# A change to a kernel

A Trainium2 kernel in raw Bass for eight cores. Each change is traced through the code before it is run; then its result is given, and at the end why.

## The kernel

This version passes the check below. Parts that the changes do not touch are left out, as marked.

~~~python
import math
import numpy as np
import ml_dtypes
import concourse.bass as bass
import concourse.mybir as mybir
from concourse.bass_utils import run_bass_kernel_spmd
F32 = mybir.dt.float32
BF16 = mybir.dt.bfloat16
I32 = mybir.dt.int32
AF = mybir.ActivationFunctionType
ALU = mybir.AluOpType
AX = mybir.AxisListType
S = 2048
DM = 2048
H = 16
NOPE = 128
RD = 64
VD = 128
QL = 768
KVL = 512
HID = 5632
NQ = 1024
NT = 16
SCALE = float(1.0 / math.sqrt(192.0))
LN_EPS = 1e-5
RMS_EPS = 1e-6
MAGIC = 8388608.0
# ... lines 28 to 36 stand in the diff
LOOK = 3
ROOT_BITS = float(0x1FBD1DF5)
C_HI = 6.28125
C_MID = float(np.float32(2 * np.pi - C_HI))
C_LO = float(np.float64(2 * np.pi) - np.float64(C_HI) - np.float64(np.float32(C_MID)))
INV2PI = float(1.0 / (2 * np.pi))
LOG1E4_32 = float(np.log(10000.0) / 32.0)
class Count:
    def __init__(self, nc, name, table):
        self.guard = nc.semaphore(name)
        self.h = self.guard.__enter__()
        self.name, self.table, self.n = name, table, 0
    def up(self, *key, by=1):
        self.n += by
        self.table[(self.name,) + key] = self.n
        return self.h, by
    def dma(self, *key):
        return self.up(*key, by=16)
    def also(self, *key):
        self.table[(self.name,) + key] = self.n
    def at(self, *key):
        return self.h, self.table.get((self.name,) + key, 1)
    def now(self):
        return self.h, self.n
class Alloc:
# ... lines 62 to 74 left out
    def ps(self, name, shape, dt=F32):
        return self.put(name, self.nc.psum_tensor("%s__%d" % (name, self.k), shape, dt))
    def free(self, *names):
        for name in sorted(names, key=lambda n: -self.order[n]):
            self.guards.pop(name).__exit__(None, None, None)
            self.order.pop(name)
class Mem:
    pass
def dram(nc):
# ... lines 84 to 86 left out
    d.x_own = inp("x_own", [NQ, DM])
    d.x_oth = inp("x_oth", [NQ, DM])
# ... lines 89 to 98 left out
    d.w_o = inp("w_o", [H * VD, DM])
    d.wg = inp("wg", [NH, 128, DM], I32)
    d.s_gate_t = inp("s_gate_t", [128, NH])
    d.wu = inp("wu", [NH, 128, DM], I32)
    d.s_up_t = inp("s_up_t", [128, NH])
    d.wd = inp("wd", [4, 11, 128, 2048], I32)
    d.s_down_b = inp("s_down_b", [128, DM])
    d.y_out = nc.dram_tensor("y", [NQ, DM], F32, kind="ExternalOutput").ap()
    d.x1_scr = nc.dram_tensor("x1_scr", [NQ, DM], F32, kind="Internal").ap()
    return d
def memory(nc):
    al, m = Alloc(nc), Mem()
    m.al = al
    sb, ps = al.sb, al.ps
    def at(name, shape, dt, kb):
        return nc.alloc_sbuf_tensor_at(name, shape, dt, offset=BASE + int(kb * 1024))
# ... lines 115 to 120 left out
    m.sgate_c = sb("sgate_c", [128, NH], F32)
    m.sup_c = sb("sup_c", [128, NH], F32)
# ... lines 123 to 133 left out
    m.bnd = sb("bnd", [16, NQ], BF16)
    m.kvn = [sb("kvn%d" % i, [128, KVL + RD], BF16) for i in range(2)]
    m.x = [at("x%d" % i, [128, DM], F32, 8 * i if i < 4 else 140 + 8 * (i - 4)) for i in range(6)]
    m.ta, m.tk, m.t1, m.t2 = [at("trig%d" % i, [128, NT, 32], F32, 32 + 2 * i) for i in range(4)]
# ... lines 138 to 142 left out
    m.wo_sb = at("wo_sb", [128, 16, DM], BF16, 0)
    m.kvT = at("kvT", [128, 4, S], BF16, 64)
    m.kpe = at("kpe", [65, S], BF16, 80)
    m.cqT = at("cqT", [128, 6, NQ], BF16, 84)
    m.cos = at("cos", [128, NT, 32], F32, 96)
    m.sin = at("sin", [128, NT, 32], F32, 98)
    m.wcq = at("wcq", [128, 16, QL], BF16, 100)
    m.wq = [at("wq%d" % i, [128, 6, 1024], BF16, 100 + 12 * i) for i in range(3)]
    m.wuv = at("wuv", [128, 4, H * VD], BF16, 124)
    m.h = [at("h%d" % i, [128, DM], BF16, 164 + 4 * i) for i in range(2)]
    m.hT = [at("hT%d" % i, [128, 16, 128], BF16, 172 + 4 * i) for i in range(2)]
    m.gkv = at("gkv", [128, KVL], F32, 198)
    m.wkvr = at("wkvr", [128, 16, KVL + RD], BF16, 180)
    m.qa = at("qa", [128, 32, 32], F32, 152)
    m.qb = at("qb", [128, 32, 32], F32, 156)
    m.qr = [at("qr%d" % i, [128, H, 2, 32], BF16, 160 + 2 * i) for i in range(2)]
    m.qrs = [at("qrs%d" % i, [128, H, RD], BF16, 164 + 2 * i) for i in range(2)]
    m.qsq = [at("qsq%d" % i, [128, 512], BF16, 96 + 2 * i) for i in range(2)]
    m.q = at("q", [128, H, NQ], BF16, 136)
    m.qpe = at("qpe", [65, H, NQ], BF16, 168)
    m.kno = [at("kno%d" % i, [128, S], BF16, 84 + 4 * i) for i in range(KRING)]
    m.p = [at("p%d" % i, [128, 512], BF16, 108 + i) for i in range(4)]
    m.rec = [at("rec%d" % i, [128, 512], F32, 112 + 2 * i) for i in range(2)]
    m.ksq = at("ksq", [128, S], BF16, 116)
    m.kpe_sq = at("kpe_sq", [64, S], BF16, 120)
# ... lines 168 to 182 stand in the diff
    m.ps_cq = ps("ps_cq", [128, 1024])
    m.ps_t = ps("ps_t", [128, 8, 128], BF16)
    al.free("ps_t", "ps_cq", "ps_v1", "ps_v0", "ps_kv", "ps_h")
    m.ps_nq = ps("ps_nq", [128, 1024])
    m.ps_q = [ps("ps_q%d" % i, [128, 512]) for i in range(2)]
    m.ps_qp = ps("ps_qp", [128, 32, 32])
    m.ps_qt = ps("ps_qt", [64, 16, 128], BF16)
    al.free("ps_qt", "ps_qp")
    m.ps_q += [ps("ps_q%d" % i, [128, 512]) for i in (2, 3)]
    m.ps_k = [ps("ps_k%d" % i, [128, 512]) for i in range(2)]
    al.free("ps_k1", "ps_k0", "ps_q3", "ps_q2", "ps_q1", "ps_q0", "ps_nq")
    m.ps_s = [ps("ps_s%d" % i, [128, 512]) for i in range(3)]
    m.ps_cx = [ps("ps_cx%d" % i, [128, 512]) for i in range(2)]
    m.ps_sm = [ps("ps_sm%d" % i, [128, 512]) for i in range(2)]
    m.ps_f = ps("ps_f", [128, 512])
    al.free("ps_f", "ps_sm1", "ps_sm0", "ps_cx1", "ps_cx0", "ps_s2", "ps_s1", "ps_s0")
# ... lines 199 to 209 stand in the diff
    def __init__(self, nc, table):
        self.every = []
        def c(name):
            self.every.append(Count(nc, name, table))
            return self.every[-1]
        self.pe, self.dve, self.act, self.pool = c("pe_done"), c("dve_done"), c("act_done"), c("pool_done")
        self.pos_in, self.gkv_in, self.small = c("pos_in"), c("gkv_in"), c("small_in")
        self.x_in = [c("x_in%d" % i) for i in range(6)]
        self.xr_in = [c("xr_in%d" % i) for i in range(2)]
        self.wkvr_in = [c("wkvr_in%d" % i) for i in range(4)]
        self.wcq_in = [c("wcq_in%d" % i) for i in range(4)]
        self.wuv_in = c("wuv_in")
        self.wq_in = [c("wq_in%d" % i) for i in range(3)]
        self.wuk_in = [c("wuk_in%d" % i) for i in range(2)]
        self.bound_in = c("bound_in")
        self.wo_in = [c("wo_in%d" % i) for i in range(16)]
        self.x1_out = [c("x1_out0"), c("x1_out1")]
        self.stg_in = [c("stg_in%d" % i) for i in range(STG)]
        self.s_down_in = c("s_down_in")
        self.x1_in = [c("x1_in%d" % i) for i in range(4)]
        self.y_out = [c("y_out%d" % i) for i in range(4)]
    def leave(self):
# ... lines 232 to 263 left out
def sync_program(e, d, m, s):
    def rows(n):
        src = d.x_oth if n < 8 else d.x_own
        e.dma_start(out=m.x[x_slot(n)][:, :], in_=src[(n % 8) * 128:(n % 8 + 1) * 128, :]).then_inc(*s.x_in[x_slot(n)].dma(n))
    rows(0)
    e.dma_start(out=m.pos[:, :], in_=d.pos).then_inc(*s.pos_in.dma("positions"))
    rows(1)
    e.dma_start(out=m.gkv[:, :], in_=d.g_kv_b).then_inc(*s.gkv_in.dma("g kv"))
    for n in range(2, NT):
        if 4 <= n < 8:
            e.wait_ge(*s.act.at("h", n - 4))
        elif n >= 10:
            e.wait_ge(*s.act.at("h", n - 2))
        rows(n)
        if n == 5:
            for out_t, in_t in ((m.second[:, :], d.second), (m.gq[:, :], d.g_q_b),
                                (m.sgate_c[:, :], d.s_gate_t), (m.sup_c[:, :], d.s_up_t)):
                e.dma_start(out=out_t, in_=in_t).then_inc(*s.small.dma("constants"))
    for h in range(H):
        e.wait_ge(*s.dve.at("bound", h))
        e.dma_start(out=m.qpe[64:65, h, :], in_=m.bnd[h:h + 1, :]).then_inc(*s.bound_in.dma(h))
    sync_second(e, d, m, s)
def gpsimd_program(e, d, m, s):
# ... lines 287 to 293 left out
    for i in range(4):
        e.dma_start(out=m.wkvr[:, 4 * i:4 * i + 4, :], in_=d.w_kvr[:, 4 * i:4 * i + 4, :]).then_inc(*s.wkvr_in[i].dma("kvr"))
    e.wait_ge(*s.pe.at("kv", 0))
    for i in range(4):
        e.dma_start(out=m.wcq[:, 4 * i:4 * i + 4, :], in_=d.w_cq[:, 4 * i:4 * i + 4, :]).then_inc(*s.wcq_in[i].dma("cq"))
    e.wait_ge(*s.pe.at("kv", 5))
    e.dma_start(out=m.wuv[:, :, :], in_=d.w_uv).then_inc(*s.wuv_in.dma("uv"))
    e.wait_ge(*s.pe.at("projected", NT - 1))
    e.dma_start(out=m.wq[0][:, :, :], in_=d.w_uq_pe).then_inc(*s.wq_in[0].dma("pe"))
    e.dma_start(out=m.wq[1][:, :, :], in_=d.w_uq_no[0, :, :, :]).then_inc(*s.wq_in[1].dma("no", 0))
    e.wait_ge(*s.pe.at("v", 63))
    e.dma_start(out=m.wq[2][:, :, :], in_=d.w_uq_no[1, :, :, :]).then_inc(*s.wq_in[2].dma("no", 1))
    qa = m.qa[:, :, :].rearrange("p (h two) f -> p h two f", two=2)
    qb = m.qb[:, :, :].rearrange("p (h two) f -> p h two f", two=2)
    for t in range(8):
        b = t % 2
        e.wait_ge(*s.dve.at("q products", t))
        if t >= 2:
            e.wait_ge(*s.pe.at("q turned", t - 2))
            e.wait_ge(*s.act.at("q pe squares", t - 2))
        e.tensor_tensor(m.qr[b][:, :, 0, :], qa[:, :, 0, :], qb[:, :, 1, :], ALU.subtract).then_inc(*pool.up("q lower", t))
        e.tensor_tensor(m.qr[b][:, :, 1, :], qa[:, :, 1, :], qb[:, :, 0, :], ALU.add).then_inc(*pool.up("q rotated", t))
    e.wait_ge(*s.pe.at("q pe", 7))
    for g in range(2):
        e.dma_start(out=m.wuk[g][:, :, :], in_=d.w_uk[g, :, :, :]).then_inc(*s.wuk_in[g].dma(g))
    def key_squares(h, n):
# ... lines 320 to 322 left out
        sl = slice(n * 512, (n + 1) * 512)
        e.tensor_tensor(m.ksq[:, sl], m.kno[h % KRING][:, sl], m.kno[h % KRING][:, sl], ALU.mult).then_inc(*pool.up("k squares", h, n))
# ... lines 325 to 327 left out
    for i in range(NU + 2):
        if i < NU and is_masked(i):
            a0 = start_of(i)
            e.wait_ge(*s.act.at("exp", i))
            e.tensor_tensor(m.p[i % 4][:, a0:a0 + 64], m.p[i % 4][:, a0:a0 + 64], m.mask[:, :], ALU.mult).then_inc(*pool.up("masked", i))
        if i >= 4 and key_step(i - 4) is not None:
            key_squares(head_of(i - 4) + LOOK, key_step(i - 4))
        if i >= 2 and (i - 2) % UNITS == 20:
            h = head_of(i - 2)
            if h:
                e.wait_ge(*s.pe.at("values", h * UNITS - 1))
                e.dma_start(out=m.wo_sb[:, h - 1, :], in_=d.w_o[(h - 1) * 128:h * 128, :]).then_inc(*s.wo_in[h - 1].dma("o"))
            if h in (3 - LOOK, 7 - LOOK):
                g = 2 if h == 3 - LOOK else 3
                e.wait_ge(*s.pe.at("k", 4 * g - 5, 3))
                e.dma_start(out=m.wuk[g % 2][:, :, :], in_=d.w_uk[g, :, :, :]).then_inc(*s.wuk_in[g % 2].dma(g))
    e.wait_ge(*s.pe.at("values", NU - 1))
    e.dma_start(out=m.wo_sb[:, H - 1, :], in_=d.w_o[(H - 1) * 128:H * 128, :]).then_inc(*s.wo_in[H - 1].dma("o"))
    gpsimd_second(e, d, m, s)
def tensor_program(t, d, m, s):
    pe = s.pe
    def turn(n):
# ... lines 350 to 355 left out
        for c in range(16):
            i = t.transpose(m.ps_h[:, c, :], m.h[n % 2][:, c * 128:(c + 1) * 128], m.iden[:, :])
            if c in (7, 15):
                i.then_inc(*pe.up("turned", n, c // 8))
# ... lines 360 to 384 left out
    def turn_kv(n):
# ... lines 386 to 389 left out
        elif n:
# ... lines 391 to 393 left out
        t.transpose(m.ps_t[0:64, 4, :], m.kvn[n % 2][:, KVL:KVL + RD], m.iden[:, :]).then_inc(*pe.up("kv turned", n))
    def turn_cq(n):
# ... lines 396 to 399 left out
        i.then_inc(*pe.up("cq turned", n))
    def values(pair, part):
# ... lines 402 to 404 left out
        kc = 2 * pair + part
# ... lines 406 to 438 left out
    def rotated_part(n):
# ... lines 440 to 446 left out
        for c in range(6):
            for half in range(2):
                i = t.matmul(qp[:, half * 512:(half + 1) * 512], m.cqT[:, c, n * 128:(n + 1) * 128],
                             m.wq[0][:, c, half * 512:(half + 1) * 512], start=(c == 0), stop=(c == 5))
        i.then_inc(*pe.up("q pe", n))
    def turn_queries(n):
# ... lines 453 to 458 left out
        i.then_inc(*pe.up("q turned", n))
    def query_head(h):
        if h % 8 == 0:
            t.wait_ge(*s.wq_in[1 + h // 8].at("no", h // 8))
        for n in range(2):
            j = 2 * h + n
            if h < 8:
                if h:
                    t.wait_ge(*(s.act if n else s.dve).at("q", j - 2))
                elif n:
                    t.wait_ge(*s.dve.at("v", 62))
            elif h < 10:
# ... lines 471 to 503 left out
    def key_norms(h, n, out):
        t.wait_ge(*s.pool.at("k squares", h, n))
        t.wait_ge(*s.act.at("k pe squares"))
        sl = slice(n * 512, (n + 1) * 512)
# ... lines 508 to 531 left out
    for i in range(NU + 2):
        if i < NU:
# ... lines 534 to 538 left out
            elif i == 2:
# ... lines 540 to 549 left out
        if n is not None:
            if n:
                t.wait_ge(*s.act.at("k", hk, n - 1))
            elif h:
# ... lines 554 to 569 left out
def vector_program(v, d, m, s):
    dve = s.dve
    def after():
        v.wait_ge(*dve.now())
# ... lines 574 to 578 left out
    after()
# ... lines 580 to 584 left out
    for n in range(NT):
        v.tensor_scalar(m.ta[:, n, :], m.invf[:, :], m.pos[:, n:n + 1], None, ALU.mult).then_inc(*dve.up("angle"))
    after()
    v.tensor_scalar(m.tk[:, :, :], m.ta[:, :, :], INV2PI, None, ALU.mult).then_inc(*dve.up("turns"))
    after()
    v.tensor_scalar(m.tk[:, :, :], m.tk[:, :, :], MAGIC, None, ALU.add).then_inc(*dve.up("turns up"))
    after()
    v.tensor_scalar(m.tk[:, :, :], m.tk[:, :, :], -MAGIC, None, ALU.add).then_inc(*dve.up("turns whole"))
    for part in (C_HI, C_MID, C_LO):
        after()
        v.tensor_scalar(m.t1[:, :, :], m.tk[:, :, :], part, None, ALU.mult).then_inc(*dve.up("part"))
        after()
        v.tensor_sub(m.ta[:, :, :], m.ta[:, :, :], m.t1[:, :, :]).then_inc(*dve.up("reduced"))
    v.wait_ge(*s.act.at("sine"))
    v.tensor_mul(m.t1[:, :, :], m.tk[:, :, :], m.tk[:, :, :]).then_inc(*dve.up("sine squared"))
    def stats(n):
# ... lines 601 to 606 left out
        after()
# ... lines 608 to 610 left out
        after()
        v.tensor_scalar(st[:, 28:29], st[:, 24:25], st[:, 27:28], -1.0, ALU.mult, ALU.mult).then_inc(*dve.up("shift", n))
    def turned_left(n):
        v.wait_ge(*s.pe.at("turned", n, 0))
# ... lines 615 to 617 left out
    def kv_rows(n):
# ... lines 619 to 621 left out
        after()
        if n >= 2:
            v.wait_ge(*s.pe.at("kv turned", n - 2))
        v.scalar_tensor_tensor(m.kvn[n % 2][:, 0:KVL], kv_bank(m, n)[:, :], rs[:, 4:5], m.gkv[:, :],
                               ALU.mult, ALU.mult).then_inc(*dve.up("kv", n))
    def rotate_key(n):
        v.wait_ge(*(s.act.at("cq dev", n) if n >= 8 else s.pe.at("projected", n)))
        kr = m.ps_cq[:, QL:QL + RD].rearrange("p (two f) -> p two f", two=2)
        v.tensor_tensor(m.ra[:, 0:2, :], kr, m.cos[:, n, :].unsqueeze(1).to_broadcast([128, 2, 32]), ALU.mult).then_inc(*dve.up("k cos", n))
        v.tensor_tensor(m.ra[:, 2:4, :], kr, m.sin[:, n, :].unsqueeze(1).to_broadcast([128, 2, 32]), ALU.mult).then_inc(*dve.up("k sin", n))
        after()
        v.tensor_sub(m.kvn[n % 2][:, KVL:KVL + 32], m.ra[:, 0, :], m.ra[:, 3, :]).then_inc(*dve.up("k lower", n))
        v.tensor_add(m.kvn[n % 2][:, KVL + 32:KVL + 64], m.ra[:, 1, :], m.ra[:, 2, :]).then_inc(*dve.up("k rotated", n))
    def cq_rows(n):
        rs = m.rs[n % 2]
        v.reciprocal(rs[:, 5:6], rs[:, 3:4]).then_inc(*dve.up("cq rdev", n))
        after()
        if n >= 10:
            v.wait_ge(*s.pe.at("cq turned", n - 2))
        v.scalar_tensor_tensor(m.cqn[n % 2][:, :], m.ps_cq[:, 0:QL], rs[:, 5:6], m.gq[:, :],
                               ALU.mult, ALU.mult).then_inc(*dve.up("cq", n))
    def cq_columns(n):
        v.wait_ge(*s.pe.at("cq turned", n))
# ... lines 645 to 654 left out
    v.tensor_mul(m.tk[:, :, :], m.tk[:, :, :], m.t2[:, :, :]).then_inc(*dve.up("half sine"))
    after()
    v.tensor_scalar(m.tk[:, :, :], m.tk[:, :, :], 2.0, None, ALU.mult).then_inc(*dve.up("sine 2"))
    v.tensor_scalar(m.t2[:, :, :], m.t1[:, :, :], -2.0, 1.0, ALU.mult, ALU.add).then_inc(*dve.up("cosine 2"))
    after()
    v.tensor_mul(m.t1[:, :, :], m.tk[:, :, :], m.t2[:, :, :]).then_inc(*dve.up("half sine 4"))
    after()
    v.tensor_mul(m.t2[:, :, :], m.tk[:, :, :], m.tk[:, :, :]).then_inc(*dve.up("sine 2 squared"))
    after()
    v.tensor_scalar(m.sin[:, :, :], m.t1[:, :, :], 2.0, None, ALU.mult).then_inc(*dve.up("sin"))
    v.tensor_scalar(m.cos[:, :, :], m.t2[:, :, :], -2.0, 1.0, ALU.mult, ALU.add).then_inc(*dve.up("cos"))
    for n in range(8):
# ... lines 667 to 672 left out
        if n == 7:
            v.wait_ge(*s.small.at("constants"))
            v.tensor_scalar(m.mask[64:128, :], m.mdif[64:128, :], 0.0, m.second[64:128, 0:1], ALU.mult, ALU.add).then_inc(*dve.up("mask"))
# ... lines 676 to 702 left out
    def query_sums(n):
        v.wait_ge(*s.act.at("q pe squares", n))
        v.reduce_sum(m.qsf[:, n % 2, :], m.qrs[n % 2][:, :, :], AX.X).then_inc(*dve.up("q pe sums of", n))
        after()
# ... lines 707 to 710 left out
    for n in range(8):
# ... lines 712 to 714 left out
        v.tensor_tensor(m.qa[:, :, :], m.ps_qp[:, :, :], m.cos[:, 8 + n, :].unsqueeze(1).to_broadcast([128, 32, 32]),
                        ALU.mult).then_inc(*dve.up("q cos", n))
        v.tensor_tensor(m.qb[:, :, :], m.ps_qp[:, :, :], m.sin[:, 8 + n, :].unsqueeze(1).to_broadcast([128, 32, 32]),
                        ALU.mult).then_inc(*dve.up("q products", n))
# ... lines 719 to 724 left out
    def key_rows(h, n, ps):
        v.wait_ge(*s.pe.at("k", h, n))
        v.tensor_copy(m.kno[h % KRING][:, n * 512:(n + 1) * 512], ps).then_inc(*dve.up("k", h, n))
    def key_max(h, n, ps):
        v.wait_ge(*s.pe.at("k norms", h, n))
        v.reduce_max(m.kmx[:, n:n + 1], ps, AX.X).then_inc(*dve.up("k max", h, n))
    def bound(h):
        k2, z, r, w = m.kmx[:, 16:17], m.kmx[:, 17:18], m.kmx[:, 18:19], m.kmx[:, 19:20]
        after()
        v.reduce_max(k2, m.kmx[:, 0:4], AX.X).then_inc(*dve.up("k max of", h))
        after()
        v.tensor_scalar(z.bitcast(I32), k2.bitcast(I32), 0.5, ROOT_BITS, ALU.mult, ALU.add).then_inc(*dve.up("root guess", h))
        after()
        v.reciprocal(r, z).then_inc(*dve.up("over guess", h))
        after()
        v.scalar_tensor_tensor(w, k2, r, z, ALU.mult, ALU.add).then_inc(*dve.up("root", h))
        after()
# ... lines 742 to 745 left out
        v.tensor_scalar(m.bnd[:, :], m.qn[:, :], w, -0.51, ALU.mult, ALU.mult).then_inc(*dve.up("bound", h))
# ... lines 747 to 756 left out
    def normalise(p):
        h, sl, b = p // 2, p % 2, p % 2
        v.wait_ge(*s.pe.at("values", h * UNITS + (UNITS - 1 if sl else 7)))
        v.reciprocal(m.rec[b][:, :], m.ps_sm[b][:, :]).then_inc(*dve.up("one over sum", p))
        after()
        v.scalar_tensor_tensor(m.q[:, h, sl * 512:(sl + 1) * 512], m.ps_cx[b][:, :], 1.0, m.rec[b][:, :],
                               ALU.mult, ALU.mult).then_inc(*dve.up("ctx", p))
# ... lines 764 to 773 left out
def kv_columns(copy, e, m, s, count, n):
    off, c0 = (64, n * 256) if n < 8 else (0, (n - 8) * 256)
    e.wait_ge(*s.pe.at("kv turned", n))
# ... lines 777 to 780 left out
def scalar_program(a, d, m, s):
    act = s.act
    def after():
        a.wait_ge(*act.now())
    a.wait_ge(*s.pool.at("iota freq"))
    a.activation(m.invf[:, :], m.invfr[:, :], AF.Exp, scale=-LOG1E4_32).then_inc(*act.up("freq"))
    a.wait_ge(*s.dve.at("reduced"))
    a.activation(m.tk[:, :, :], m.ta[:, :, :], AF.Sin, scale=0.25).then_inc(*act.up("sine"))
    def deviation(n):
        st = m.st[n % 3]
        a.wait_ge(*s.dve.at("var", n))
        a.activation(st[:, 26:27], st[:, 25:26], AF.Sqrt, bias=m.epsln[:, 0:1]).then_inc(*act.up("dev", n))
    def normalise(n):
        st = m.st[n % 3]
        a.wait_ge(*s.dve.at("shift", n))
        if n >= 2:
            a.wait_ge(*s.pe.at("turned", n - 2, 1))
        a.activation(m.h[n % 2][:, :], m.x[x_slot(n)][:, :], AF.Identity, bias=st[:, 28:29], scale=st[:, 27:28]).then_inc(*act.up("h", n))
    def turned_right(n):
        a.wait_ge(*s.pe.at("turned", n, 1))
        if n >= 2:
            a.wait_ge(*s.pe.at("projected", n - 2))
        a.activation(m.hT[n % 2][:, 8:16, :], m.ps_h[:, 8:16, :], AF.Copy).then_inc(*act.up("hT", n))
    def copy(out, in_):
        return a.activation(out, in_, AF.Copy)
    def kv_root(n):
        rs = m.rs[n % 2]
        a.wait_ge(*s.pe.at("kv", n))
        if n >= 2:
            a.wait_ge(*s.pe.at("kv turned", n - 2))
        a.activation(m.kvn[n % 2][:, 0:KVL], kv_bank(m, n)[:, :], AF.Square, accum_out=rs[:, 0:1]).then_inc(*act.up("kv squares", n))
        after()
        a.activation(rs[:, 2:3], rs[:, 0:1], AF.Sqrt, scale=1.0 / KVL, bias=m.epsrms[:, 0:1]).then_inc(*act.up("kv dev", n))
    def cq_root(n):
        rs = m.rs[n % 2]
        a.wait_ge(*s.pe.at("projected", n))
        if n >= 10:
            a.wait_ge(*s.pe.at("cq turned", n - 2))
        a.activation(m.cqn[n % 2][:, :], m.ps_cq[:, 0:QL], AF.Square, accum_out=rs[:, 1:2]).then_inc(*act.up("cq squares", n))
        after()
        a.activation(rs[:, 3:4], rs[:, 1:2], AF.Sqrt, scale=1.0 / QL, bias=m.epsrms[:, 0:1]).then_inc(*act.up("cq dev", n))
    def value_rows(n):
        kc, hg = n // 4, n % 4
        a.wait_ge(*s.pe.at("v", n))
        a.activation(m.v[:, hg * 4:(hg + 1) * 4, kc, :], m.ps_v[1][:, :].rearrange("p (h f) -> p h f", h=4), AF.Copy).then_inc(*act.up("v", n))
# ... lines 826 to 831 left out
    a.activation(m.t2[:, :, :], m.t1[:, :, :], AF.Sqrt, bias=1.0, scale=-1.0).then_inc(*act.up("trig"))
# ... lines 833 to 865 left out
    def rotated_columns(n):
        a.wait_ge(*s.pe.at("q turned", n))
        a.activation(m.qpe[0:64, :, n * 128:(n + 1) * 128], m.ps_qt[:, :, :], AF.Copy).then_inc(*act.up("q pe", n))
    def query_rows(h):
        a.wait_ge(*s.pe.at("q", 2 * h + 1))
        a.activation(m.q[:, h, 512:1024], m.ps_q[1 if h < 8 else (2 * h + 1) % 4][:, :], AF.Copy).then_inc(*act.up("q", 2 * h + 1))
        for n in (1, 0):
            if n:
                after()
# ... lines 875 to 885 left out
    rotated_squares(7)
    rotated_columns(7)
    a.wait_ge(*s.dve.at("q pe sums", 7))
    for h in range(8, H):
        query_rows(h)
    def key_rows(h, n, ps):
        a.wait_ge(*s.pe.at("k", h, n))
        a.activation(m.kno[h % KRING][:, n * 512:(n + 1) * 512], ps, AF.Copy).then_inc(*act.up("k", h, n))
    for h in range(LOOK):
        for n in (1, 3):
            key_rows(h, n, m.ps_k[1][:, :])
        if h == 0:
            a.activation(m.kpe_sq[:, :], m.kpe[0:64, :], AF.Square).then_inc(*act.up("k pe squares"))
            a.wait_ge(*s.pe.at("q norms", H - 1, 1))
            a.activation(m.qn[:, :], m.ps_nq[0:16, :], AF.Sqrt).then_inc(*act.up("q length"))
    for i in range(NU + 2):
        if i < NU:
            a0 = start_of(i)
            a.wait_ge(*s.pe.at("scores", i))
            if i >= 4:
                a.wait_ge(*s.pe.at("values", i - 4))
            a.activation(m.p[i % 4][:, a0:512], m.ps_s[i % 3][:, a0:512], AF.Exp, scale=SCALE).then_inc(*act.up("exp", i))
# ... lines 908 to 926 stand in the diff
            e.wait_ge(*s.act.at("ln2 h", tt - 2))
            e.wait_ge(*s.x1_out[b].at(tt - 2))
# ... lines 929 to 947 stand in the diff
            b = i % 4
            if i >= 4:
                e.wait_ge(*s.dve.at("y", i - 4))
                e.dma_start(out=d.y_out[((i - 4) % 8) * 128:((i - 4) % 8 + 1) * 128, (i - 4) // 8 * 512:((i - 4) // 8 + 1) * 512],
                            in_=m.y1[b][:, :]).then_inc(*s.y_out[b].dma(i - 4))
            e.dma_start(out=m.x1r[b][:, :],
                        in_=d.x1_scr[tt * 128:(tt + 1) * 128, ds * 512:(ds + 1) * 512]).then_inc(*s.x1_in[b].dma(i))
    for i in range(28, 32):
        b = i % 4
        e.wait_ge(*s.dve.at("y", i))
        e.dma_start(out=d.y_out[(i % 8) * 128:(i % 8 + 1) * 128, 1536:2048], in_=m.y1[b][:, :]).then_inc(*s.y_out[b].dma(i))
    for i in range(28, 32):
        e.wait_ge(*s.y_out[i % 4].at(i))
def o_bank(tt, ds):
    return (tt * 4 + ds + 4) % 6
def tensor_second(t, d, m, s):
    pe = s.pe
# ... lines 965 to 972 stand in the diff
                i.then_inc(*pe.up("h2 turned", tt, c // 8))
    t.wait_ge(*s.dve.at("ctx", 2 * H - 1))
    for tt in range(8):
        for ds in range(4):
            n = tt * 4 + ds
            if n >= 6:
                t.wait_ge(*s.dve.at("x1", (n - 6) // 4, (n - 6) % 4))
            for c in range(16):
                if n == 0:
                    t.wait_ge(*s.wo_in[c].at("o"))
                i = t.matmul(m.ps_o[o_bank(tt, ds)][:, :], m.q[:, c:c + 1, tt * 128:(tt + 1) * 128],
                             m.wo_sb[:, c:c + 1, ds * 512:(ds + 1) * 512], start=(c == 0), stop=(c == 15))
# ... lines 985 to 1059 stand in the diff
        for ds in range(4):
            v.wait_ge(*s.pe.at("o", tt, ds))
            if ds == 0:
                v.wait_ge(*s.xr_in[b].at("ln2", tt))
            xp = m.x1t[b][:, ds * 512:(ds + 1) * 512]
            v.tensor_add(xp, m.ps_o[o_bank(tt, ds)][:, :], xp).then_inc(*dve.up("x1", tt, ds))
            v.wait_ge(*dve.now())
            v.bn_stats(st[:, ds * 6:(ds + 1) * 6], xp).then_inc(*dve.up("x1 stats", tt, ds))
# ... lines 1068 to 1112 stand in the diff
        a.wait_ge(*s.dve.at("ln2 var", tt))
        a.activation(st[:, 26:27], st[:, 25:26], AF.Sqrt, bias=m.epsln[:, 0:1]).then_inc(*act.up("ln2 dev", tt))
        a.wait_ge(*s.dve.at("ln2 shift", tt))
        if tt >= 2:
            a.wait_ge(*s.pe.at("h2 turned", tt - 2, 1))
# ... lines 1118 to 1131 stand in the diff
    with nc.Block() as block:
        block.sync(lambda e: sync_program(e, d, m, s))
        block.tensor(lambda e: tensor_program(e, d, m, s))
        block.vector(lambda e: vector_program(e, d, m, s))
        block.scalar(lambda e: scalar_program(e, d, m, s))
        block.gpsimd(lambda e: gpsimd_program(e, d, m, s))
    s.leave()
    return nc
def build_nc():
    table = {}
    lay_out(table)
    return lay_out(table)
def up_tiles(w):
    w = np.asarray(w, dtype=np.int32).reshape(NH, 128, 16, 128)
    return np.ascontiguousarray(w.transpose(0, 3, 2, 1)).reshape(NH, 128, DM)
def down_tiles(w):
    w = np.asarray(w, dtype=np.int32).reshape(4, 512, 11, 4, 128)
    return np.ascontiguousarray(w.transpose(0, 2, 4, 3, 1)).reshape(4, 11, 128, 2048)
_cache = {}
def kernel(**inputs):
    f = lambda k: np.ascontiguousarray(np.asarray(inputs[k], dtype=np.float32))
    rows_of = lambda k, c: np.ascontiguousarray(k.reshape(c, 128, -1).transpose(1, 0, 2))
# ... lines 1154 to 1157 left out
    w = {
# ... lines 1159 to 1169 left out
        "s_down_b": wide("L0_ffn_s_down"),
        "wg": up_tiles(inputs["L0_ffn_wq_gate"]),
        "wu": up_tiles(inputs["L0_ffn_wq_up"]),
        "wd": down_tiles(inputs["L0_ffn_wq_down"]),
# ... lines 1174 to 1180 left out
    for core in range(8):
        b, half = core // 2, core % 2
        own, oth = strips[:, half, :].reshape(-1), strips[:, 1 - half, :].reshape(-1)
        sels.append((b, own))
# ... lines 1185 to 1188 left out
        m["second"] = np.full((128, 1), half, dtype=np.float32)
        in_maps.append(m)
    res = run_bass_kernel_spmd(nc, in_maps, core_ids=list(range(8)))
    y = np.empty((4, S, DM), dtype=np.float32)
    for core in range(8):
# ... lines 1194 to 1196 left out
~~~

## The check

Each version is built for the chip and then run in the instruction-level simulator with its race detector on. The run must end, and the outputs must be finite and agree with the reference within bounds. A version can fail by a data race, a semaphore race, a deadlock, NaN or inf, wrong values, a read of memory that it has not written, or a refusal by the build. The simulator fills memory that was never written with NaN and refuses most reads of bytes that still belong to an earlier tile.

## Change 1, to the kernel above

~~~diff
--- before.py
+++ after.py
@@ -28,9 +28,11 @@
 NH = HID // 128
 TOP = 229344
 BASE = TOP - 200 * 1024
-STG = 3
-RING = 6
-AHEAD = 4
+STG = 4
+RING = 12
+AHEAD = 8
+SLOTS = 11
+PIECES = 4 * NH
 UNITS = 24
 NU = H * UNITS
 KRING = 4
@@ -168,15 +170,23 @@
     m.wuk = [at("wuk%d" % i, [128, 4, 512], BF16, 100 + 4 * i) for i in range(2)]
     m.qn = at("qn", [16, NQ], F32, 132)
     m.x1t = [at("x1t%d" % i, [128, DM], F32, 64 + 8 * i) for i in range(2)]
-    m.x1r = [at("x1r%d" % i, [128, 512], F32, 64 + 2 * i) for i in range(4)]
-    m.y1 = [at("y1%d" % i, [128, 512], F32, 72 + 2 * i) for i in range(4)]
-    m.h2 = [at("h2%d" % i, [128, DM], BF16, (80, 196)[i]) for i in range(2)]
-    m.gate = [at("gate%d" % i, [128, NQ], BF16, 80 + 2 * i) for i in range(2)]
-    m.h2T = at("h2T", [128, 16, NQ], BF16, 84)
-    m.ring = [at("ring%d" % i, [128, 2048], BF16, 116 + 4 * i if i < 5 else 192) for i in range(RING)]
+    m.h2 = [at("h2%d" % i, [128, DM], BF16, 192 + 4 * i) for i in range(2)]
+    m.xc = [at("xc%d" % i, [128, 8, 512], BF16, 80 + 8 * i) for i in range(7)]
+    m.stg = [at("stg%d" % i, [128, 1024], I32, 168 + 4 * i) for i in range(STG)]
+    m.b12 = at("b12", [128, 1024], BF16, 184)
+    m.b21 = at("b21", [128, 1024], BF16, 186)
+    m.wc = [at("wc%d" % i, [128, 1024], BF16, 188 + 2 * i if i < 2 else 156 + 2 * i if i < 6 else 180 + 2 * i if i < 10 else 64)
+            for i in range(SLOTS)]
+    m.c5 = [at("c5%d" % i, [128, 512], F32, 66 + 2 * i) for i in range(2)]
+    m.c2 = at("c2", [128, 512], F32, 70)
+    m.c1 = at("c1", [128, 512], F32, 72)
+    m.c3 = at("c3", [128, 512], F32, 74)
+    m.gate = at("gate", [128, 2, NQ], BF16, 76)
     m.act = [at("act%d" % i, [128, NQ], BF16, 2 * i if i < 32 else 136 + 2 * (i - 32)) for i in range(NH)]
-    m.sdbc = at("sdbc", [128, DM], F32, 160)
-    m.stg = [at("stg%d" % i, [128, 2048], I32, 168 + 8 * i) for i in range(STG)]
+    m.ring = [at("ring%d" % i, [128, 1024], BF16, 80 + 2 * i) for i in range(RING)]
+    m.sdbc = at("sdbc", [128, DM], F32, 128)
+    m.x1r = [at("x1r%d" % i, [128, 512], F32, 104 + 2 * i) for i in range(4)]
+    m.y1 = [at("y1%d" % i, [128, 512], F32, 112 + 2 * i) for i in range(4)]
     m.ps_h = ps("ps_h", [128, 16, 128], BF16)
     m.ps_kv = ps("ps_kv", [128, 512])
     m.ps_v = [ps("ps_v%d" % i, [128, 512]) for i in range(2)]
@@ -199,11 +209,8 @@
     m.ps_o = [ps("ps_o%d" % i, [128, 512]) for i in range(6)]
     m.ps_t2 = ps("ps_t2", [128, 16, 128], BF16)
     al.free("ps_t2", *["ps_o%d" % i for i in range(6)])
-    m.ps_gate, m.ps_up = [], []
-    for i in range(2):
-        m.ps_gate.append(ps("ps_gate%d" % i, [128, 1024]))
-        m.ps_up.append(ps("ps_up%d" % i, [128, 1024]))
-    al.free("ps_gate0", "ps_gate1", "ps_up0", "ps_up1")
+    m.ps_m = [ps("ps_m%d" % i, [128, 512]) for i in range(8)]
+    al.free(*["ps_m%d" % i for i in range(8)])
     m.ps_y = [ps("ps_y%d" % i, [128, 512]) for i in range(8)]
     return m
 class Signals:
@@ -908,19 +915,31 @@
         if i >= 2 and key_step(i - 2) is not None:
             key_rows(head_of(i - 2) + LOOK, key_step(i - 2), m.ps_f[:, :])
     scalar_second(a, d, m, s)
-def ring_free(s, i):
-    return s.pe.at("used", i - RING)
+BLOCKS = ((1, 1), (0, 1), (0, 0), (1, 0))
+B22, B12, B11, B21 = range(4)
+M5, M3, M1, M2, M4, M6, M7 = range(7)
+NM = NH
+OUT = {"c12": (0, 1), "c21": (1, 0), "c22": (1, 1), "c11": (0, 0)}
+BANKS_Y = (4, 5, 6, 7, 2, 3, 0, 1)
+def piece_cast(s, n):
+    return s.act if n < PIECES else s.dve
+def slot(m, i, r):
+    return m.wc[(7 * i + r) % SLOTS]
+def product_bank(m, i, r):
+    return m.ps_m[(5 * i + {M6: M3, M7: M1}.get(r, r)) % 8]
 def sync_second(e, d, m, s):
-    def weights(i):
-        if i == 0:
+    def weights(n):
+        if n == 0:
             e.wait_ge(*s.pe.at("values", NU - 1))
-        if i >= STG:
-            e.wait_ge(*s.dve.at("cast", i - STG))
-        if i < 2 * NH:
-            src = (d.wg if i % 2 == 0 else d.wu)[i // 2, :, :]
+        if n >= STG:
+            e.wait_ge(*piece_cast(s, n - STG).at("cast", n - STG))
+        if n < PIECES:
+            i, (a, b) = n // 4, BLOCKS[n % 4]
+            src = (d.wu if i % 2 else d.wg)[i // 2 * 2 + b, :, a * 1024:(a + 1) * 1024]
         else:
-            src = d.wd[(i - 2 * NH) // 11, (i - 2 * NH) % 11, :, :]
-        e.dma_start(out=m.stg[i % STG][:, :], in_=src).then_inc(*s.stg_in[i % STG].dma(i))
+            t, half = (n - PIECES) // 2, (n - PIECES) % 2
+            src = d.wd[t // 11, t % 11, :, half * 1024:(half + 1) * 1024]
+        e.dma_start(out=m.stg[n % STG][:, :], in_=src).then_inc(*s.stg_in[n % STG].dma(n))
     for tt in range(8):
         b = tt % 2
         if tt >= 2:
@@ -929,19 +948,18 @@
         else:
             e.wait_ge(*s.pe.at("k", H - 1, 3))
         e.dma_start(out=m.x1t[b][:, :], in_=d.x_own[tt * 128:(tt + 1) * 128, :]).then_inc(*s.xr_in[b].dma("ln2", tt))
-        if tt < AHEAD:
+        if tt < STG:
             weights(tt)
-    for i in range(AHEAD, 2 * NH + 44):
-        weights(i)
+    for n in range(STG, PIECES + 88):
+        weights(n)
 def gpsimd_second(e, d, m, s):
     for tt in range(8):
         e.wait_ge(*s.dve.at("x1", tt, 3))
         e.dma_start(out=d.x1_scr[tt * 128:(tt + 1) * 128, :], in_=m.x1t[tt % 2][:, :]).then_inc(*s.x1_out[tt % 2].dma(tt))
-    e.wait_ge(*s.pe.at("o", 7, 3))
-    e.dma_start(out=m.sdbc[:, :], in_=d.s_down_b).then_inc(*s.s_down_in.dma("s_down"))
     e.wait_ge(*s.x1_out[0].at(6))
     e.wait_ge(*s.x1_out[1].at(7))
-    e.wait_ge(*s.act.at("ln2 h", 7))
+    e.wait_ge(*s.pe.at("m", NM - 1, M7))
+    e.dma_start(out=m.sdbc[:, :], in_=d.s_down_b).then_inc(*s.s_down_in.dma("s_down"))
     for ds in range(4):
         for tt in range(8):
             i = ds * 8 + tt
@@ -965,8 +983,8 @@
     def turn(tt):
         t.wait_ge(*s.act.at("ln2 h", tt))
         if tt:
-            t.wait_ge(*s.dve.at("h2T", tt - 1))
-            t.wait_ge(*s.act.at("h2T", tt - 1))
+            t.wait_ge(*s.dve.at("left read", tt - 1))
+            t.wait_ge(*s.act.at("right", tt - 1))
         for c in range(16):
             i = t.transpose(m.ps_t2[:, c, :], m.h2[tt % 2][:, c * 128:(c + 1) * 128], m.iden[:, :])
             if c in (7, 15):
@@ -985,75 +1003,157 @@
             i.then_inc(*pe.up("o", tt, ds))
         if tt:
             turn(tt - 1)
-    def gate_up(hc, which, nt):
-        g = 2 * hc + which
-        pp = (m.ps_up if which else m.ps_gate)[hc % 2]
-        for c in range(16):
-            i = t.matmul(pp[:, nt * 512:(nt + 1) * 512], m.ring[g % RING][:, c * 128:(c + 1) * 128],
-                         m.h2T[:, c:c + 1, nt * 512:(nt + 1) * 512], start=(c == 0), stop=(c == 15))
-        return i
-    t.wait_ge(*s.dve.at("h2T", 3))
-    t.wait_ge(*s.act.at("h2T", 3))
+    def product(i, r):
+        if r in (M5, M2):
+            t.wait_ge(*s.act.at("cast", 4 * i + (B22 if r == M5 else B11)))
+        else:
+            t.wait_ge(*s.dve.at("mix", i, r))
+        n = 5 * i + r - 8
+        if r == M6:
+            t.wait_ge(*s.dve.at("c12", i))
+        elif r == M7:
+            t.wait_ge(*s.dve.at("c22 part", i))
+        elif n >= 0:
+            if n % 5 == M5:
+                t.wait_ge(*s.act.at("c5", n // 5))
+            elif n % 5 == M3:
+                t.wait_ge(*s.dve.at("c22", n // 5))
+            elif n % 5 == M1:
+                t.wait_ge(*s.dve.at("c11", n // 5))
+            elif n % 5 == M2:
+                t.wait_ge(*s.act.at("c2", n // 5))
+            else:
+                t.wait_ge(*s.dve.at("c21", n // 5))
+        fresh = r not in (M6, M7)
+        for c in range(8):
+            j = t.matmul(product_bank(m, i, r)[:, :], slot(m, i, r)[:, c * 128:(c + 1) * 128], m.xc[r][:, c, :],
+                         start=(fresh and c == 0), stop=(c == 7), skip_group_check=not fresh)
+        j.then_inc(*pe.up("m", i, r))
     t.wait_ge(*s.dve.at("x1", 7, 3))
-    for which in range(2):
-        t.wait_ge(*s.dve.at("cast", which))
-        gate_up(0, which, 0)
+    t.wait_ge(*s.dve.at("tok sum", 3))
+    product(0, M5)
+    product(0, M3)
     turn(7)
-    t.wait_ge(*s.dve.at("h2T", 7))
-    t.wait_ge(*s.act.at("h2T", 7))
-    for hc in range(NH):
-        for which in range(2):
-            g = 2 * hc + which
-            if hc:
-                t.wait_ge(*s.dve.at("cast", g))
-            if hc >= 2:
-                t.wait_ge(*(s.dve.at("act", hc - 2) if which else s.act.at("silu", hc - 2)))
-            for nt in range(1 if hc == 0 else 0, 2):
-                i = gate_up(hc, which, nt)
-            i.then_inc(*pe.up("gate up", hc, which))
-            pe.also("used", g)
+    t.wait_ge(*s.dve.at("cross sum", 7))
+    product(0, M1)
+    t.wait_ge(*s.dve.at("left read", 7))
+    product(0, M2)
+    t.wait_ge(*s.act.at("right", 7))
+    product(0, M4)
+    product(0, M6)
+    t.wait_ge(*s.dve.at("cross less", 7))
+    product(0, M7)
+    for i in range(1, NM):
+        product(i, M5)
+        product(i, M3)
+        product(i, M1)
+        product(i, M2)
+        product(i, M4)
+        product(i, M6)
+        product(i, M7)
     for ds in range(4):
-        g0 = 2 * NH + ds * 11
+        g0 = PIECES + ds * 22
         def part(s0, s1, tt):
             for sec in range(s0, s1):
-                for j in range(4):
-                    hc = sec * 4 + j
-                    i = t.matmul(m.ps_y[tt][:, :], m.act[hc][:, tt * 128:(tt + 1) * 128],
-                                 m.ring[(g0 + sec) % RING][:, j * 512:(j + 1) * 512], start=(hc == 0), stop=(hc == NH - 1))
+                for j in range(2):
+                    hc = sec * 2 + j
+                    i = t.matmul(m.ps_y[BANKS_Y[tt]][:, :], m.act[hc][:, tt * 128:(tt + 1) * 128],
+                                 m.ring[(g0 - PIECES + sec) % RING][:, j * 512:(j + 1) * 512], start=(hc == 0), stop=(hc == NH - 1))
             return i
-        t.wait_ge(*s.dve.at("cast", g0))
-        t.wait_ge(*s.dve.at("cast", g0 + 1))
+        for sec in range(4):
+            t.wait_ge(*s.dve.at("cast", g0 + sec))
         for tt in range(8):
             if ds:
                 t.wait_ge(*s.dve.at("y", (ds - 1) * 8 + tt))
             elif tt == 0:
-                t.wait_ge(*s.dve.at("act", NH - 2))
+                t.wait_ge(*s.dve.at("c11", NM - 2))
+            elif tt == 3:
+                t.wait_ge(*s.act.at("c5", NM - 1))
             elif tt == 4:
-                t.wait_ge(*s.dve.at("act", NH - 1))
-            i = part(0, 2, tt)
+                t.wait_ge(*s.act.at("c2", NM - 1))
+            elif tt == 5:
+                t.wait_ge(*s.dve.at("c21", NM - 1))
+            elif tt == 6:
+                t.wait_ge(*s.dve.at("c22", NM - 1))
+            elif tt == 7:
+                t.wait_ge(*s.dve.at("c11", NM - 1))
+            i = part(0, 4, tt)
         i.then_inc(*pe.up("used", g0))
-        pe.also("used", g0 + 1)
-        for sec in range(2, 9):
+        for sec in range(1, 4):
+            pe.also("used", g0 + sec)
+        for sec in range(4, 18):
             t.wait_ge(*s.dve.at("cast", g0 + sec))
-            for j in range(4):
-                hc = sec * 4 + j
+            for j in range(2):
+                hc = sec * 2 + j
                 for tt in range(8):
-                    i = t.matmul(m.ps_y[tt][:, :], m.act[hc][:, tt * 128:(tt + 1) * 128],
-                                 m.ring[(g0 + sec) % RING][:, j * 512:(j + 1) * 512], start=False, stop=False)
+                    i = t.matmul(m.ps_y[BANKS_Y[tt]][:, :], m.act[hc][:, tt * 128:(tt + 1) * 128],
+                                 m.ring[(g0 - PIECES + sec) % RING][:, j * 512:(j + 1) * 512], start=False, stop=False)
             i.then_inc(*pe.up("used", g0 + sec))
-        t.wait_ge(*s.dve.at("cast", g0 + 9))
-        t.wait_ge(*s.dve.at("cast", g0 + 10))
+        for sec in range(18, 22):
+            t.wait_ge(*s.dve.at("cast", g0 + sec))
+        if ds == 0:
+            t.wait_ge(*s.dve.at("act", NM - 1, "c11"))
         for tt in range(8):
-            part(9, 11, tt).then_inc(*pe.up("y", ds * 8 + tt))
-        pe.also("used", g0 + 9)
-        pe.also("used", g0 + 10)
+            part(18, 22, tt).then_inc(*pe.up("y", ds * 8 + tt))
+        for sec in range(18, 22):
+            pe.also("used", g0 + sec)
 def vector_second(v, d, m, s):
     dve = s.dve
-    def cast(i):
-        v.wait_ge(*s.stg_in[i % STG].at(i))
-        if i >= RING:
-            v.wait_ge(*ring_free(s, i))
-        v.tensor_scalar(m.ring[i % RING][:, :], m.stg[i % STG][:, :], -128.0, None, ALU.add).then_inc(*dve.up("cast", i))
+    def after():
+        v.wait_ge(*dve.now())
+    def cast(n):
+        j = n - PIECES
+        v.wait_ge(*s.stg_in[n % STG].at(n))
+        if j >= RING:
+            v.wait_ge(*s.pe.at("used", n - RING))
+        else:
+            v.wait_ge(*s.pe.at("m", NM - 1, (M5, M3, M1)[j // 4]))
+        v.tensor_scalar(m.ring[j % RING][:, :], m.stg[n % STG][:, :], -128.0, None, ALU.add).then_inc(*dve.up("cast", n))
+    def left_first(tt):
+        half, cols = tt // 4, slice(tt % 4 * 128, (tt % 4 + 1) * 128)
+        turned, x11 = m.ps_t2[:, 0:8, :], m.xc[M3][:, :, cols]
+        v.wait_ge(*s.pe.at("h2 turned", tt, 0))
+        if half == 0:
+            v.tensor_copy(x11, turned).then_inc(*dve.up("left read", tt))
+        else:
+            v.tensor_sub(m.xc[M6][:, :, cols], turned, x11).then_inc(*dve.up("left less", tt))
+    def left_rest(tt):
+        half, cols = tt // 4, slice(tt % 4 * 128, (tt % 4 + 1) * 128)
+        turned = m.ps_t2[:, 0:8, :]
+        x11, x22, less = m.xc[M3][:, :, cols], m.xc[M4][:, :, cols], m.xc[M7][:, :, cols]
+        v.wait_ge(*s.act.at("right", tt))
+        if half == 0:
+            v.wait_ge(*dve.at("left read", tt))
+            v.tensor_add(m.xc[M5][:, :, cols], x11, less).then_inc(*dve.up("tok sum", tt))
+            return
+        v.tensor_add(m.xc[M1][:, :, cols], x11, x22).then_inc(*dve.up("cross sum", tt))
+        v.tensor_add(m.xc[M2][:, :, cols], turned, x22).then_inc(*dve.up("left read", tt))
+        v.tensor_sub(less, less, x22).then_inc(*dve.up("cross less", tt))
+    def blend(i, r):
+        if i >= NM:
+            return
+        b11, b22 = slot(m, i, M2), slot(m, i, M5)
+        x, y, op, casts = {M3: (m.b12, b22, ALU.subtract, (B22, B12)), M1: (b11, b22, ALU.add, (B22, B11)),
+                           M4: (m.b21, b11, ALU.subtract, (B11, B21)), M6: (b11, m.b12, ALU.add, (B12, B11)),
+                           M7: (m.b21, b22, ALU.add, (B22, B21))}[r]
+        v.wait_ge(*s.act.at("cast", 4 * i + casts[1]))
+        n = 7 * i + r - SLOTS
+        if n >= 0:
+            v.wait_ge(*s.pe.at("m", n // 7, n % 7))
+        elif r >= 2:
+            v.wait_ge(*s.pe.at("o", 7, 3))
+            if r >= 6 or i:
+                v.wait_ge(*s.pe.at("h2 turned", 7, 1))
+        v.tensor_tensor(slot(m, i, r)[:, :], x[:, :], y[:, :], op).then_inc(*dve.up("mix", i, r))
+    def gated(i, which, c):
+        if i % 2 == 0:
+            return
+        a, b = OUT[which]
+        hc = i // 2 * 2 + b
+        after()
+        v.wait_ge(*s.act.at("silu", i - 1, which))
+        v.scalar_tensor_tensor(m.act[hc][:, a * 512:(a + 1) * 512], c[:, :], m.sup_c[:, hc:hc + 1],
+                               m.gate[:, b, a * 512:(a + 1) * 512], ALU.mult, ALU.mult).then_inc(*dve.up("act", i, which))
     for tt in range(8):
         b = tt % 2
         st = m.st2[b]
@@ -1068,45 +1168,118 @@
         v.wait_ge(*dve.now())
         v.bn_aggr(st[:, 24:26], st[:, 0:24]).then_inc(*dve.up("ln2 var", tt))
         if tt:
-            h2t_left(v, m, s, tt - 1)
-        if tt < AHEAD:
-            cast(tt)
+            left_first(tt - 1)
         v.wait_ge(*s.act.at("ln2 dev", tt))
         v.reciprocal(st[:, 27:28], st[:, 26:27]).then_inc(*dve.up("ln2 rdev", tt))
         v.wait_ge(*dve.now())
         v.tensor_scalar(st[:, 28:29], st[:, 24:25], st[:, 27:28], -1.0, ALU.mult, ALU.mult).then_inc(*dve.up("ln2 shift", tt))
-    h2t_left(v, m, s, 7)
-    for hc in range(NH):
-        for g in (2 * hc + AHEAD, 2 * hc + AHEAD + 1):
-            cast(g)
-        v.wait_ge(*s.pe.at("gate up", hc, 1))
-        v.wait_ge(*s.act.at("silu", hc))
-        v.scalar_tensor_tensor(m.act[hc][:, :], m.ps_up[hc % 2][:, :], m.sup_c[:, hc:hc + 1], m.gate[hc % 2][:, :],
-                               ALU.mult, ALU.mult).then_inc(*dve.up("act", hc))
+        if tt:
+            left_rest(tt - 1)
+        if tt == 4:
+            blend(0, M3)
+    left_first(7)
+    blend(0, M1)
+    left_rest(7)
+    blend(0, M4)
+    blend(0, M6)
+    blend(0, M7)
+    for i in range(NM):
+        c5 = m.c5[i % 2]
+        v.wait_ge(*s.pe.at("m", i, M3))
+        v.wait_ge(*s.act.at("c5", i))
+        if i >= 2 and i % 2:
+            v.wait_ge(*s.act.at("silu", i - 1, "c12"))
+        v.tensor_add(m.c3[:, :], product_bank(m, i, M3)[:, :], c5[:, :]).then_inc(*dve.up("c12", i))
+        blend(i + 1, M3)
+        blend(i + 1, M1)
+        if i == NM - 1:
+            cast(PIECES)
+            cast(PIECES + 1)
+        gated(i, "c12", m.c3)
+        v.wait_ge(*s.act.at("c2", i))
+        if i % 2:
+            v.wait_ge(*s.act.at("silu", i - 1, "c22"))
+        v.tensor_sub(m.c1[:, :], product_bank(m, i, M1)[:, :], m.c2[:, :]).then_inc(*dve.up("c22 part", i))
+        blend(i + 1, M4)
+        if i == NM - 1:
+            cast(PIECES + 2)
+            cast(PIECES + 3)
+        v.wait_ge(*s.pe.at("m", i, M4))
+        v.tensor_sub(c5[:, :], product_bank(m, i, M4)[:, :], c5[:, :]).then_inc(*dve.up("c11 part", i))
+        v.tensor_add(m.c2[:, :], product_bank(m, i, M4)[:, :], m.c2[:, :]).then_inc(*dve.up("c21", i))
+        gated(i, "c21", m.c2)
+        blend(i + 1, M6)
+        if i == NM - 1:
+            cast(PIECES + 4)
+            cast(PIECES + 5)
+        v.wait_ge(*s.pe.at("m", i, M6))
+        v.wait_ge(*dve.at("c22 part", i))
+        v.tensor_add(m.c1[:, :], product_bank(m, i, M6)[:, :], m.c1[:, :]).then_inc(*dve.up("c22", i))
+        gated(i, "c22", m.c1)
+        blend(i + 1, M7)
+        v.wait_ge(*s.pe.at("m", i, M7))
+        v.wait_ge(*dve.at("c11 part", i))
+        v.tensor_add(c5[:, :], product_bank(m, i, M7)[:, :], c5[:, :]).then_inc(*dve.up("c11", i))
+        gated(i, "c11", c5)
+    cast(PIECES + 6)
+    cast(PIECES + 7)
     v.wait_ge(*s.s_down_in.at("s_down"))
     for ds in range(4):
-        for sec in range(11):
-            i = 2 * NH + ds * 11 + sec + AHEAD
-            if i < 2 * NH + 44:
-                cast(i)
+        for sec in range(22):
+            n = PIECES + ds * 22 + sec + AHEAD
+            if n < PIECES + 88:
+                cast(n)
         for tt in range(8):
             i = ds * 8 + tt
             b = i % 4
             v.wait_ge(*s.pe.at("y", i))
             if i >= 4:
                 v.wait_ge(*s.y_out[b].at(i - 4))
-            v.tensor_mul(m.y1[b][:, :], m.ps_y[tt][:, :], m.sdbc[:, ds * 512:(ds + 1) * 512]).then_inc(*dve.up("scaled", i))
+            v.tensor_mul(m.y1[b][:, :], m.ps_y[BANKS_Y[tt]][:, :], m.sdbc[:, ds * 512:(ds + 1) * 512]).then_inc(*dve.up("scaled", i))
             v.wait_ge(*s.x1_in[b].at(i))
             v.wait_ge(*dve.now())
             v.tensor_add(m.y1[b][:, :], m.y1[b][:, :], m.x1r[b][:, :]).then_inc(*dve.up("y", i))
-def h2t_left(v, m, s, tt):
-    v.wait_ge(*s.pe.at("h2 turned", tt, 0))
-    v.tensor_copy(m.h2T[:, 0:8, tt * 128:(tt + 1) * 128], m.ps_t2[:, 0:8, :]).then_inc(*s.dve.up("h2T", tt))
 def scalar_second(a, d, m, s):
     act = s.act
-    def h2t_right(tt):
+    def right(tt):
         a.wait_ge(*s.pe.at("h2 turned", tt, 1))
-        a.activation(m.h2T[:, 8:16, tt * 128:(tt + 1) * 128], m.ps_t2[:, 8:16, :], AF.Copy).then_inc(*act.up("h2T", tt))
+        out = m.xc[M7] if tt < 4 else m.xc[M4]
+        a.activation(out[:, :, tt % 4 * 128:(tt % 4 + 1) * 128], m.ps_t2[:, 8:16, :], AF.Copy).then_inc(*act.up("right", tt))
+    def cast(i, j):
+        if i >= NM:
+            return
+        n = 4 * i + j
+        a.wait_ge(*s.stg_in[n % STG].at(n))
+        if j == B12:
+            out = m.b12
+            if i:
+                a.wait_ge(*s.dve.at("mix", i - 1, M6))
+        elif j == B21:
+            out = m.b21
+            if i:
+                a.wait_ge(*s.dve.at("mix", i - 1, M7))
+        else:
+            r = M5 if j == B22 else M2
+            out = slot(m, i, r)
+            k = 7 * i + r - SLOTS
+            if k >= 0:
+                a.wait_ge(*s.pe.at("m", k // 7, k % 7))
+                if k % 7 == M2:
+                    a.wait_ge(*s.dve.at("mix", k // 7, M6))
+            elif i:
+                a.wait_ge(*s.pe.at("h2 turned", 7, 1))
+            elif r == M2:
+                a.wait_ge(*s.pe.at("o", 7, 3))
+        a.activation(out[:, :], m.stg[n % STG][:, :], AF.Copy, bias=-128.0).then_inc(*act.up("cast", n))
+    def silu(i, which, c):
+        if i % 2:
+            return
+        ta, b = OUT[which]
+        a.wait_ge(*s.dve.at(which, i))
+        if i:
+            a.wait_ge(*s.dve.at("act", i - 1, which))
+        a.activation(m.gate[:, b, ta * 512:(ta + 1) * 512], c[:, :], AF.Silu,
+                     scale=m.sgate_c[:, i + b:i + b + 1]).then_inc(*act.up("silu", i, which))
     for tt in range(8):
         b = tt % 2
         st = m.st2[b]
@@ -1118,14 +1291,37 @@
         a.activation(m.h2[b][:, :], m.x1t[b][:, :], AF.Identity, bias=st[:, 28:29],
                      scale=st[:, 27:28]).then_inc(*act.up("ln2 h", tt))
         if tt:
-            h2t_right(tt - 1)
-    h2t_right(7)
-    for hc in range(NH):
-        a.wait_ge(*s.pe.at("gate up", hc, 0))
-        if hc >= 2:
-            a.wait_ge(*s.dve.at("act", hc - 2))
-        a.activation(m.gate[hc % 2][:, :], m.ps_gate[hc % 2][:, :], AF.Silu,
-                     scale=m.sgate_c[:, hc:hc + 1]).then_inc(*act.up("silu", hc))
+            right(tt - 1)
+        if tt in (2, 3):
+            cast(0, tt - 2)
+    cast(0, B11)
+    right(7)
+    cast(0, B21)
+    for i in range(NM):
+        c5 = m.c5[i % 2]
+        a.wait_ge(*s.pe.at("m", i, M5))
+        if i >= 2 and i % 2:
+            a.wait_ge(*s.dve.at("act", i - 2, "c11"))
+        elif i >= 2:
+            a.wait_ge(*act.at("silu", i - 2, "c11"))
+        else:
+            a.wait_ge(*s.x1_out[0].at(6))
+            a.wait_ge(*s.x1_out[1].at(7))
+        a.activation(c5[:, :], product_bank(m, i, M5)[:, :], AF.Copy).then_inc(*act.up("c5", i))
+        cast(i + 1, B22)
+        cast(i + 1, B12)
+        cast(i + 1, B11)
+        silu(i, "c12", m.c3)
+        cast(i + 1, B21)
+        a.wait_ge(*s.pe.at("m", i, M2))
+        if i and i % 2 == 0:
+            a.wait_ge(*s.dve.at("act", i - 1, "c21"))
+        elif i:
+            a.wait_ge(*act.at("silu", i - 1, "c21"))
+        a.activation(m.c2[:, :], product_bank(m, i, M2)[:, :], AF.Copy).then_inc(*act.up("c2", i))
+        silu(i, "c21", m.c2)
+        silu(i, "c22", m.c1)
+        silu(i, "c11", c5)
 def lay_out(table):
     nc = bass.Bass("TRN2", target_bir_lowering=False)
     d, m, s = dram(nc), memory(nc), Signals(nc, table)
~~~

### Trace

1. Hunks in order.
- Constants: STG 4, RING 12, AHEAD 8, SLOTS 11, PIECES 176.
- Memory: `h2`, seven `xc`, four `stg`, `b12`/`b21`, eleven `wc`, `c5`/`c2`/`c1`/`c3`, `gate`, `ring`, `sdbc`, `x1r`, `y1` are placed anew.
- PSUM: eight one-bank `ps_m` replace gate/up.
- Sync and gpsimd: half-size weight pieces; `sdbc` moves behind `m(43,M7)`.
- Tensor: seven products per step, 44 steps, then the down projection with `BANKS_Y`.
- Vector: operand sums, blends, combinations, down casts.
- Scalar: weight casts by `AF.Copy, bias=-128.0`, PSUM copies, Silu.

2. Algebra. `BLOCKS` gives B(a,b), a the contraction half, b the hidden block. `xc[M3]`=A11, `xc[M7]` starts as A12, `xc[M4]`=A22. The sums give M5=(A11+A12)B22, M6=(A21-A11)(B11+B12), M1=(A11+A22)(B11+B22), M2=(A21+A22)B11, M7=(A12-A22)(B21+B22), M3=A11(B12-B22), M4=A22(B21-B11). The code forms c12=M3+M5, c21=M2+M4, c22=M1-M2+(M3+M6), c11=(M1+M7)+M4-M5. These are Strassen's four outputs. Blended weights lie within -256..255, integers that bf16 holds exactly; only the token sums gain rounding.

3. Do `gate` and `act` indices match? Even i is gate, odd i up; `i // 2 * 2 + b` is the hidden block in both, and i=43 ends at 43. `sgate_c[:, i + b:...]` agrees. Down pieces: `hc = sec * 2 + j` covers 0..43 over 22 sections.

4. SBUF map in KiB: act0-31 0-64; wc10 64-66; c5 66-70; c2, c1, c3 70-76; gate 76-80; xc 80-136; act32-43 136-160; wc2-5 160-168; stg 168-184; b12, b21 184-188; wc0-1 188-192; wc6-9 192-200 over h2. Nothing passes 200. Late ring 80-104 lies over xc[0..2], x1r over xc[3], y1 over xc[4], sdbc over xc[6].

5. First writes over old data. wc2-5 overlap `m.q`: `blend` waits `o(7,3)` for r>=2, and the scalar cast has `elif r == M2` for slot 3. wc6 (i=0, M7) waits `h2 turned(7,1)`. For i=1: slot 7 (B22 cast) waits the same. Slot 8 is `blend(1, M3)`, n=-3, r=1: neither branch applies. Does it overwrite h2[1] while turn(7) reads? `blend(0, M7)` earlier on the same queue had `if r >= 6 or i` and waited it, so turn(7) is over. Slot 10 at 64 lies on x1t0: the scalar queue already waited both `x1_out` counts before `c5(0)`. c3 and c1 follow through the wait on `c5`.

6. Slot reuse, (7i+r)%11. B22(i+1) replaces M2's slot of i-1, which blends M1, M4, M6 also read: `if k % 7 == M2` waits `mix(i-1,M6)`, the last of them. M4(i+1) replaces B22(i), read by `blend(i, M7)`; that reader is earlier on VectorE itself, a strict FIFO as the Trainium skill's TensorE page puts it, and PE's reader is waited as `m(i,M5)`. B11(i+1) replaces M7(i-1), waited through PE. The other blend slots are read by PE only. b12 waits mix M6, b21 waits mix M7, their final readers.

7. PSUM banks, (5i+r)%8. i=0: 0-4; i=1: 5,6,7,0,1; i=42: 2-6; i=43: 7,0,1,2,3. Banks 0-5 held `ps_o`; `x1(7,3)` is waited before product(0,M5). Banks 6, 7 held `ps_t2`; `left read(7)` and `right(7)` precede step 1. The user eight back is released by its last reader: c5, c22, c11, c2 or c21 (c21 follows the other M4 read in order). M6 accumulates in M3's bank after `c12`; M7 in M1's after `c22 part`. No other start lands there between, and PE sets the bits itself, so start=False adds, per the PSUM page of the Trainium skill. VectorE reads M1, M3, M4 banks; ScalarE reads M5 and M2: no shared bank.

8. Is c3 exposed at i=1, where `if i >= 2 and i % 2` skips the Silu wait? VectorE waits `act.at("c5", 1)`, and c5(1) stands after all four Silus of step 0 on the scalar queue with one cumulative count. That closes it. c5 at i>=2 waits `act(i-2,"c11")` or the Silu; c2 likewise for c21; gate waits `act(i-1, which)`. In-place results read again by VectorE (`c1`, `c5`) have `dve.at` waits; `gated` has `after()`.

9. `ps_t2` turnover. For tt>=4 the left half is read twice; `left read` is recorded only by the second read, and turn(tt+1) waits it. `left_rest(tt-1)` stands after `ln2 shift(tt)`, so `ln2 h(tt)` and then `right(tt-1)` can issue. No cycle. turn(7) follows M5 and M3 of step 0, whose needs (`tok sum(3)`, `mix(0,M3)`) are produced at tt=4.

10. Middle trip deadlock check. Scalar: c5(i), casts B22, B12, B11 of i+1, silu c12, B21, c2(i). Vector: c12(i), blends M3, M1, then c22 part waiting c2(i). B21 needs mix(i,M7), issued in trip i-1. B11 needs m(i-1,M7), which needs c22 part(i-1), already passed. Stage reload waits four pieces back. The waits always point backward.

11. Tail. cast(176..179) waits m(43,M5), 180-183 M3, 184-187 M1, matching ring bytes over xc[0..2]. Banks 4,5,6 are released by c11(42), 7 by c5(43), 2 by c2, 3 by c21, 0 by c22, 1 by c11: exactly `BANKS_Y` with its waits. hc 42/43 come in section 21, after `act(43,"c11")`. With 8 casts ahead, j=29 needs used(17), which PE issues without y; j=30 needs used(18), recorded at y(7). It flows. x1r, y1 and sdbc follow m(43,M7).

12. Legality. Two-input vector operations take at most one PSUM operand; nothing goes to GpSimd's PSUM side. `AF.Copy` with a float bias and `skip_group_check` are the new forms; ACTIVATE takes immediate bias, but the Trainium skill does not say how the builder treats it for Copy.

13. Weighing: no fault followed to an end. Riskiest new access is `blend(1, M3)` into wc8 over h2[1], closed by `blend(0, M7)`'s wait. Residual risk lies in Copy's bias and the looser rounding of token sums. The forecast is a pass.

Verdict before the run: it passes the check (chance of passing: 80 in 100).

### Result

The version passed the check. It also gave the right result on a Trainium2 chip.

## Why change 1 passed

A near version failed with a data race:

~~~text
RaceCondition: Single-core race (core 0)
READ(c1_132) without proper synchronization with prior op WRITE(c1_132) which is DVE instruction #721, but this READ is only synchronized with DVE instructions through #718.
Prior Instruction I-12733 : DVE TensorTensor out=[dt.float32@c1_132_set:[[512, 128], [1, 512]]] in=[dt.float32@ps_m2__58_set:[[512, 128], [1, 512]], dt.float32@c2_131_set:[[512, 128], [1, 512]]] op=AluOpType.subtract  update:S[dve_done]++1
Current Instruction I-12744 : DVE TensorTensor out=[dt.float32@c1_132_set:[[512, 128], [1, 512]]] in=[dt.float32@ps_m1__57_set:[[512, 128], [1, 512]], dt.float32@c1_132_set:[[512, 128], [1, 512]]] op=AluOpType.add  update:S[dve_done]++1
~~~

From that version to this one:

~~~diff
--- before.py
+++ after.py
@@ -1214,8 +1214,10 @@
             cast(PIECES + 5)
         v.wait_ge(*s.pe.at("m", i, M6))
+        v.wait_ge(*dve.at("c22 part", i))
         v.tensor_add(m.c1[:, :], product_bank(m, i, M6)[:, :], m.c1[:, :]).then_inc(*dve.up("c22", i))
         gated(i, "c22", m.c1)
         blend(i + 1, M7)
         v.wait_ge(*s.pe.at("m", i, M7))
+        v.wait_ge(*dve.at("c11 part", i))
         v.tensor_add(c5[:, :], product_bank(m, i, M7)[:, :], c5[:, :]).then_inc(*dve.up("c11", i))
         gated(i, "c11", c5)
@@ -1301,5 +1303,7 @@
         if i >= 2 and i % 2:
             a.wait_ge(*s.dve.at("act", i - 2, "c11"))
-        elif i < 2:
+        elif i >= 2:
+            a.wait_ge(*act.at("silu", i - 2, "c11"))
+        else:
             a.wait_ge(*s.x1_out[0].at(6))
             a.wait_ge(*s.x1_out[1].at(7))
@@ -1313,4 +1317,6 @@
         if i and i % 2 == 0:
             a.wait_ge(*s.dve.at("act", i - 1, "c21"))
+        elif i:
+            a.wait_ge(*act.at("silu", i - 1, "c21"))
         a.activation(m.c2[:, :], product_bank(m, i, M2)[:, :], AF.Copy).then_inc(*act.up("c2", i))
         silu(i, "c21", m.c2)
~~~

The version holds because each value that VectorE or ScalarE rewrites in place is waited for, even by the engine that wrote it. The easiest place to break is `m.c1`. It is written by `v.tensor_sub(m.c1[:, :], product_bank(m, i, M1)[:, :], m.c2[:, :])` and read back by the later add of the M6 product.

In even steps `gated` returns before its `after()`, so nothing else on that queue orders the pair. The line that does is `v.wait_ge(*dve.at("c22 part", i))`.

The near version lacked it. Its message names exactly this pair: the subtract I-12733, DVE instruction #721, and the add I-12744, synchronized only through #718. The checker thus does not count VectorE's queue order as completion of the earlier instruction. The Trainium skill's VectorE page states the same rule: the DRAIN does not make a same-engine read-after-write safe.

The added wait for `c11 part` closes a like pair on `c5`. The added Silu waits are of another kind: they hold ScalarE's rewrite of `c5` or `c2` until its own earlier Silu has read it. No run shows whether each would be reported alone. Whether the near version gives wrong values on a chip was not run.

The algebra holds too: the four outputs are Strassen's, and the M6 and M7 matmuls add onto M3 and M1 with `start=False`.

The trace in hindsight. The forecast was right. Step 8 decided it: it names the `dve.at` waits on `c1` and `c5` and the Silu waits on `c5` and `c2`, which are the lines the near version lacked. It gave them a clause and did not rank them as the riskiest place.

Step 5's slot 8 claim rests on `blend(0, M7)` having waited for PE, which holds. Step 6 reaches a true conclusion by a weak reason in "that reader is earlier on VectorE itself, a strict FIFO": issue order is not completion. A wait does order that reader: `blend(i + 1, M4)` waits for the B21 cast of step i+1, and that cast has itself waited for `mix(i, M7)`.

The result settles the doubts over Copy's bias and rounding.

To carry over. When a change combines values in place on one engine, check that each later read of the result waits for the earlier instruction to complete, on that engine's own count or through another engine's, especially where a helper that holds the wait returns early.
